# A change to a kernel

A Trainium2 kernel in raw Bass. Each change is traced through the code before it is run; then its result is given, and at the end why.

## The inputs

From the reference program:

~~~python
kernel_name = 'mk_decoder_postln_d1_seqx_r8_0bf160'
~~~

The reference program's inputs, by name, type and shape:

~~~text
x: float32 [8, 128, 512]
ctx_4096: float32 [8, 128, 512]
mask_1x1xSxS2_ff0: float32 [1, 1, 128, 128]
L0_xattn_q_proj_w: float32 [4096, 512]
L0_xattn_k_proj_w: float32 [1024, 512]
L0_xattn_v_proj_w: float32 [1024, 512]
L0_xattn_o_proj_w: float32 [512, 4096]
L0_xattn_q_norm_w: float32 [128]
L0_xattn_k_norm_w: float32 [128]
L0_ffn_gate_w: float32 [513, 3]
L0_ffn_gate_b: float32 [3]
L0_ffn_w1: float32 [3, 512, 512]
L0_ffn_b1: float32 [3, 512]
L0_ffn_w2: float32 [3, 512, 512]
L0_ffn_b2: float32 [3, 512]
~~~

## The kernel

This version passes the check below. Parts that the changes do not touch are left out, as marked.

~~~python
from contextlib import ExitStack
import concourse.bass as bass
from concourse import mybir
F32 = mybir.dt.float32
F32R = mybir.dt.float32r
ACT = mybir.ActivationFunctionType
ALU = mybir.AluOpType
AX = mybir.AxisListType.X
P = 128
B = 8
D = 512
KT = D // P
T = B * P
HALF_T = T // 2
G = 8
R = 4
# ... lines 17 to 20 left out
E = 3
VIS = int(P * 0.3)
EPS = 1e-5
NT = G * B
# ... lines 25 to 31 left out
        self.eng, self.sem, self.base, self.n = eng, sem, 0, 0
# ... lines 33 to 36 left out
class Semaphores:
    def __init__(self, sem):
# ... lines 39 to 67 left out
        self.x_hi_done = sem("x_hi_done")
        self.x_lo_done = sem("x_lo_done")
# ... lines 70 to 73 left out
        self.wo_lo_done = sem("wo_lo_done")
        self.wo_used = sem("wo_used")
        self.q_done = sem("q_done")
# ... lines 77 to 81 left out
        self.s_done = sem("s_done")
# ... lines 83 to 106 left out
        self.g_sub = sem("g_sub")
        self.g_exp = sem("g_exp")
        self.picked = sem("picked")
        self.choice_out = sem("choice_out")
        self.choice_saved = sem("choice_saved")
        self.pattern = sem("pattern")
        self.bias_dma = sem("bias_dma")
        self.bias_hi_done = sem("bias_hi_done")
        self.bias_done = sem("bias_done")
        self.pre_done = sem("pre_done")
        self.act_done = sem("act_done")
        self.hidden = sem("hidden")
# ... lines 119 to 138 left out
def after(eng, sem, value):
    if not isinstance(value, int) or value > 0:
        eng.wait_ge(sem, value)
def build(nc, x_nat, x_cols, x_rows, ctx_t, mask, wq_t, wkv_t, wo_t, qn_w, kn_w,
          gate_c, gate_last, gate_bias, w1, b1, w2, b2, out, q_dram, p_dram):
    with ExitStack() as stack:
        cur = [(nc.sbuf_base + 63) // 64 * 64]
        at = {}
        def sb(name, shape, dt=F32):
            size = 4
            for n in shape[1:]:
                size *= n
            at[name] = cur[0]
            t = nc.alloc_sbuf_tensor_at(name, shape, dt, offset=cur[0])
            cur[0] += (size + 31) // 32 * 32
            assert cur[0] <= nc.sbuf_usable_end, (name, cur[0])
            return t
        def bank(name):
            return stack.enter_context(nc.psum_tensor(name, [P, 512], F32))
        ident = sb("ident", [P, P])
# ... lines 159 to 163 left out
        ones = sb("ones", [P, 1])
# ... lines 165 to 173 left out
        owns = sb("owns", [P, 2, 2])
        sign = sb("sign", [P, 1])
# ... lines 176 to 189 left out
        wq_hi_a = sb("wq_hi_a", [P, 4, D], F32R)
        wq_lo_a = sb("wq_lo_a", [P, 4, D], F32R)
        k_t = sb("k_t", [P, G, T])
        v_all = sb("v_all", [P, B, G * P])
        at_ab = cur[0]
        cur[0] = at["v_all"]
        ctx_hl = sb("ctx_hl", [P, B, 2, 512], F32R)
        assert cur[0] == at_ab
        cur[0] = at["v_all"]
        ctx_raw = sb("ctx_raw", [P, B, 2, 512])
        wk_hi = sb("wk_hi", [P, KT, G * P], F32R)
        wk_lo = sb("wk_lo", [P, KT, G * P], F32R)
        wv_hi = sb("wv_hi", [P, KT, G * P], F32R)
        wv_lo = sb("wv_lo", [P, KT, G * P], F32R)
        at_k_only = cur[0]
        cur[0] = at["wk_lo"]
        wk_raw = sb("wk_raw", [P, KT, G * P])
        cur[0] = at["wv_lo"]
        wv_raw = sb("wv_raw", [P, KT, G * P])
# ... lines 209 to 219 left out
        sc_p = sb("sc_p", [P, CG, B])
        k_raw = sb("k_raw", [P, G, P])
        k_ss = sb("k_ss", [P, 2, G])
# ... lines 223 to 230 stand in the diff
            hl, m = ("hi", "lo")[n % 2], n // 2
            o = (m + 2) % KT
            wo_slots[o, hl] = sb(f"wo_{hl}{o}", [P, D], F32R)
# ... lines 234 to 250 left out
        def wq_slot(m):
            n = m % RING
            if n < 4:
                return wq_hi_a[:, n, :], wq_lo_a[:, n, :]
            return wq_b[n, "hi"][:], wq_b[n, "lo"][:]
        def wo_slot(m):
            n = m % RING
            return wo_slots[n, "hi"][:], wo_slots[n, "lo"][:]
        def over(name, where, shape, dt=F32, skip=0):
# ... lines 260 to 273 stand in the diff
        pick_b = [over("pick_pre", "blockmask", [P, P], F32R), over("pick_out", "raw", [P, P], F32R, 4 * E * D)]
        expert = [sb(f"expert{h}", [P, 2, KT], mybir.dt.int32) for h in range(2)]
        gt = [sb("gt0", [P, 62, 4]), over("gt1", "v_lo", [P, 62, 4])]
        assert at["gt0"] + 62 * 16 <= at["raw"] + 4 * 4 * D
        gates_t = [over("gates_t0", "q_b", [P, HALF_T]), over("gates_t1", "v_hi", [P, HALF_T])]
        tanh_a = [over("tanh_a0", "q_n", [P, D]), over("tanh_a1", "sx", [P, D])]
        gelu_a = [over("gelu_a0", "q_b", [P, D]), over("gelu_a1", "p_b", [P, D])]
        hid = [over("hid0", "mask_sb", [P, D]), over("hid1", "pt", [P, D])]
        ht_hi = [over("ht_hi0", "q_t", [P, KT, P], F32R), over("ht_hi1", "pt", [P, KT, P], F32R, 4 * D)]
        ht_lo = [over("ht_lo0", "q_t", [P, KT, P], F32R, 4 * D), over("ht_lo1", "pt_hi", [P, KT, P], F32R)]
        L_RAW, L_VS, L_RATIO, L_SUM, L_MAX, L_SUB, L_EXP, L_PROB = 0, 3, 5, 6, 9, 10, 13, 18
        L_MIN2, L_MAX2, L_GE2, L_PICK, L_TMP, L_TOP, L_VAL, L_COLS, L_SEL, L_D, L_COEF = 21, 23, 25, 27, 30, 32, 38, 40, 49, 58, 60
        pb = [bank(f"bank{i}") for i in range(8)]
# ... lines 287 to 294 left out
        PRE_BANKS = (1, 3)
        TURN_BANK = 5
        Y_BANKS = (0, 4)
        SLOTS = 2 * B
# ... lines 299 to 311 stand in the diff
            def load_kv(n):
                raw_w = (wk_raw, wv_raw)[n // 8]
                sp.dma_start(raw_w[:, n % 4, bass.ts(n // 4 % 2, 512)], wkv_t[n]).then_inc(s.kv_dma[n], 16)
            def load_ctx(i):
                sp.dma_start(ctx_raw[:, i, 1, :], ctx_t[i]).then_inc(s.ctx_dma[i], 16)
            def load_cols(i):
                after(sp, s.a_scores, i - 1)
                sp.dma_start(cols[:, i % 2, :], x_cols[i]).then_inc(s.cols_dma[i % 2], 16)
            def load_rows(i):
                after(sp, s.a_msg, i - 1)
                sp.dma_start(rows[:, i % 2, :], x_rows[i]).then_inc(s.rows_dma[i % 2], 16)
            def load_x(half):
                c = slice(256 * half, 256 * half + 256)
                sp.dma_start(x1[:, :, c], x_nat[:, :, c].rearrange("b c l -> c b l")).then_inc(s.x_dma[half], 16)
# ... lines 326 to 340 left out
            ):
                sp.dma_start(dst, src).then_inc(s.const_dma, 16)
# ... lines 343 to 357 left out
            def load_wq(m):
                after(sp, s.wq_lo_done, m - 1)
                sp.dma_start(raw[:, m % 2, :], wq_t[m]).then_inc(s.wq_dma[m % 2], 16)
            def load_wo(m):
                after(sp, s.wo_lo_done, m - 1)
                sp.dma_start(raw[:, 2 + m % 2, :], wo_t[m]).then_inc(s.wo_dma[m % 2], 16)
            def q_out(t):
                n = t % 2
                sp.wait_ge(s.q_blocked, t + 1)
                after(sp, s.q_in_dma[n], 16 * NB * (t // 2))
                sp.dma_start(q_dram[n], q_b[:]).then_inc(s.q_out_dma[n], 16)
            def q_in(t):
                n = t % 2
                sp.wait_ge(s.q_out_dma[n], 16 * (t // 2 + 1))
                after(sp, s.s_done, t - 1)
                blocks = q_dram[n].rearrange("(i c) (j f) -> j c i f", i=NB, j=NB)
                for j in range(NB):
                    sp.dma_start(q_t[NR * j:NR * j + NR, n], blocks[j]).then_inc(s.q_in_dma[n], 16)
            def p_out(t):
                n = t % 2
                sp.wait_ge(s.p_blocked, t + 1)
                after(sp, s.p_in_dma[n], 16 * NB * (t // 2))
                sp.dma_start(p_dram[n], p_b[:]).then_inc(s.p_out_dma[n], 16)
            def p_in(t):
                n = t % 2
                sp.wait_ge(s.p_out_dma[n], 16 * (t // 2 + 1))
                after(sp, s.p_lo_done, t - 1)
                blocks = p_dram[n].rearrange("(i c) (j f) -> j c i f", i=NB, j=NB)
                for j in range(NB):
                    sp.dma_start(pt[NR * j:NR * j + NR, n].rearrange("p (i f) -> p i f", i=NB),
                                 blocks[j]).then_inc(s.p_in_dma[n], 16)
# ... lines 389 to 394 stand in the diff
            load_wo(0)
            load_wo(1)
# ... lines 397 to 403 left out
            q_in(2)
            q_out(3)
# ... lines 406 to 411 stand in the diff
                    load_wo(3)
                if j == 1 and 0 < g < G - 1:
                    load_wq(4 * g + 6)
                if j == 2 and g < G - 1:
# ... lines 416 to 418 left out
                if j == 3 and g < G - 1:
                    load_wo(4 * g + 4)
                if j == 4 and g < G - 1:
                    load_wo(4 * g + 5)
                if j == 4 and g < G - 2:
                    load_wq(4 * g + 8)
                if j == 5 and g < G - 2:
                    load_wq(4 * g + 9)
                if j == 6 and g < G - 1:
                    load_wo(4 * g + 6)
                if j == 7 and g < G - 1:
                    load_wo(4 * g + 7)
                p_in(i)
                if i + 4 < NT:
# ... lines 433 to 460 stand in the diff
            sp.wait_ge(s.store, 16 * B)
        @block.gpsimd
        def _(pool):
# ... lines 464 to 467 left out
            link(pool.memset(ident[:], 1.0))
            keep(ident[:], ALU.is_equal, 0, [[-1, P]], 1)
# ... lines 470 to 473 left out
            pool.memset(ones[:], 1.0)
# ... lines 475 to 478 left out
            def split(hi, lo, raw, hi_done, lo_done, n):
                shape = list(raw.shape)
                unit = ones[:] if len(shape) == 2 else ones[:].unsqueeze(1)
                pool.tensor_tensor(hi, raw, unit.to_broadcast(shape), ALU.mult).then_inc(hi_done, 1)
                pool.wait_ge(hi_done, n + 1)
                pool.tensor_tensor(lo, raw, hi, ALU.subtract).then_inc(lo_done, 1)
# ... lines 485 to 496 left out
            def keys_rsqrt(i):
                pool.wait_ge(s.k_mean, i + 1)
                rsqrt(k_rstd[:], k_ms[:], G).then_inc(s.k_rsqrt, 1)
# ... lines 500 to 503 left out
            def split_wq(m):
                pool.wait_ge(s.wq_dma[m % 2], 16 * (m // 2 + 1))
                if m >= RING:
                    g, k = (m - RING) // KT, (m - RING) % KT
                    if k == KT - 1:
                        pool.wait_ge(s.q_done, B * g + B)
                    else:
                        pool.wait_ge(s.wq_used, 3 * g + k + 1)
                hi, lo = wq_slot(m)
                split(hi, lo, raw[:, m % 2, :], s.wq_hi_done, s.wq_lo_done, m)
            def split_wo(m):
# ... lines 515 to 521 left out
                hi, lo = wo_slot(m)
# ... lines 523 to 559 left out
            def split_ff(first, end):
                for n in range(first, end):
                    w, e, k = FF[n]
                    c = bass.ts(e, D)
                    pool.wait_ge(s.ff_dma[n], 16)
                    split(w_hi[w, k][:, c], w_lo[w, k][:, c], w_raw[w, k][:, c], s.ff_hi_done, s.ff_lo_done, n)
            for i in range(NT):
                g, j = i // B, i % B
                last = g == G - 1
                if i + 3 < NT:
# ... lines 570 to 593 left out
                if j == 5 and not last:
                    split_wo(4 * g + 4)
                if j == 6 and not last:
# ... lines 597 to 615 stand in the diff
        def _(act):
            def copy(dst, src):
                return act.activation(dst, src, ACT.Copy)
            def split_kv(first, end):
                for n in range(first, end):
                    act.wait_ge(s.kv_dma[n], 16)
                    hi, raw_w = ((wk_hi, wk_raw), (wv_hi, wv_raw))[n // 8]
                    cols_ = bass.ts(n // 4 % 2, 512)
                    copy(hi[:, n % 4, cols_], raw_w[:, n % 4, cols_]).then_inc(s.kv_hi_done, 1)
# ... lines 625 to 627 left out
            def square_keys(n, i, half):
                act.wait_ge(s.k_projected, n + 1)
                after(act, s.k_mean, i - 1)
                after(act, s.k_squared, n)
                for c in range(4):
                    ins = act.activation(junk[:, bass.ts(c, P)], pb[K_BANKS[i % 2][half]][:, bass.ts(c, P)], ACT.Square,
                                         accum_out=k_ss[:, i % 2, 4 * half + c:4 * half + c + 1])
                ins.then_inc(s.k_squared, 1)
            def save_keys(i, half):
# ... lines 637 to 639 left out
                act.activation(k_t[:, 4 * half:4 * half + 4, bass.ts(i, P)], pb[5][:].rearrange("p (g t) -> p g t", g=4),
                               ACT.Copy, scale=wqk[:, 0:1]).then_inc(s.k_saved, 1)
            def save_values(i):
                act.wait_ge(s.v_done, 2 * B - 1 if i == B - 2 else 2 * i + 2)
                for half in range(2):
# ... lines 645 to 651 stand in the diff
            square_keys(0, 0, 0)
            split_kv(6, 8)
            self_exp(1)
# ... lines 655 to 676 left out
            def square_q(t):
                act.wait_ge(s.q_done, t + 1)
                after(act, s.q_mean, t - 1)
# ... lines 680 to 697 left out
            def save_p(t):
                act.wait_ge(s.p_in_dma[t % 2], 16 * NB * (t // 2 + 1))
                after(act, s.pv_done, t)
                copy(pt_hi[:], pt[:, t % 2, :]).then_inc(s.p_hi_done, 1)
            def save_attention(t):
                act.wait_ge(s.pv_done, t + 1)
                after(act, s.o_done, t)
                copy(at_hi[:], pb[PV_BANK][:].rearrange("p (h t) -> p h t", h=R)).then_inc(s.at_hi_done, 1)
            def row_sum(b):
                act.wait_ge(s.ln_out, B + b + 1)
                act.wait_ge(s.q_squared, NT)
# ... lines 709 to 719 left out
            for i in range(NT):
# ... lines 721 to 732 left out
                if i >= NT - 3:
                    if i == NT - 3:
                        act.wait_ge(s.v_lo_done, 2 * G)
# ... lines 736 to 741 left out
            def save_gates(half):
                act.wait_ge(s.gates_done, half + 1)
                copy(gates_t[half][0:2 * E, :], pb[GATE_BANKS[half]][0:2 * E, :]).then_inc(s.gates_saved, 1)
# ... lines 745 to 747 left out
            def save_choice(half):
                act.wait_ge(s.choice_out, half + 1)
                copy(gt[half][:, L_SEL:L_SEL + 9, :], pb[SMALL_BANKS[half]][:, 16:52].rearrange("p (r b) -> p r b", r=9)).then_inc(s.choice_saved, 1)
            def activate(n):
# ... lines 752 to 754 left out
                after(act, s.hidden, n - 1)
                src = pb[PRE_BANKS[n % 2]][:]
# ... lines 757 to 759 left out
            def save_hidden(n):
                act.wait_ge(s.h_turned, n + 1)
                after(act, s.y_done, n - 1)
                copy(ht_hi[n % 2][:], pb[TURN_BANK][:].rearrange("p (m t) -> p m t", m=KT)).then_inc(s.hid_hi_done, 1)
# ... lines 764 to 774 left out
            for n in range(SLOTS):
# ... lines 776 to 779 left out
                if n == 0:
                    save_gates(1)
                if n + 2 < SLOTS:
# ... lines 783 to 789 stand in the diff
            link = Chain(dve, s.dve_link)
            def rest(lo, raw, hi):
                return dve.tensor_tensor(lo, raw, hi, ALU.subtract)
            def split_kv(first, end):
                for n in range(first, end):
                    dve.wait_ge(s.kv_hi_done, n + 1)
                    hi, lo, raw_w = ((wk_hi, wk_lo, wk_raw), (wv_hi, wv_lo, wv_raw))[n // 8]
                    cols_ = bass.ts(n // 4 % 2, 512)
                    rest(lo[:, n % 4, cols_], raw_w[:, n % 4, cols_], hi[:, n % 4, cols_]).then_inc(s.kv_lo_done, 1)
            def key_means(i):
                dve.wait_ge(s.k_squared, 3 if i == 0 else 2 * i + 2)
                after(dve, s.k_rsqrt, i)
                dve.tensor_scalar(k_ms[:], k_ss[:, i % 2, :], 1.0 / P, EPS, ALU.mult, ALU.add).then_inc(s.k_mean, 1)
            def norm_keys(i):
                dve.wait_ge(s.k_rsqrt, i + 1)
                after(dve, s.k_turned, 2 * i)
                for half in range(2):
                    g = slice(4 * half, 4 * half + 4)
                    ins = dve.tensor_tensor(k_raw[:, g, :], pb[K_BANKS[i % 2][half]][:].rearrange("p (g d) -> p g d", g=4),
                                            k_rstd[:, g].unsqueeze(2).to_broadcast([P, 4, P]), ALU.mult)
                ins.then_inc(s.k_normed, 1)
            def self_scores(i):
                dve.wait_ge(s.a_scores, i + 1)
                after(dve, s.a_probs_t, i)
                link(dve.tensor_tensor(block_p[:], pb[0][:].rearrange("p (g n) -> p g n", g=CG),
                                       blockmask[:].unsqueeze(1).to_broadcast([P, CG, P]), ALU.mult))
                dve.tensor_reduce(sc[:], block_p[:].rearrange("p g (l m) -> p g m l", m=B), AX,
                                  ALU.add).then_inc(s.a_extracted, 1)
                dve.wait_ge(s.a_extracted, i + 1)
                link(dve.tensor_reduce(sc_max[:], sc[:], AX, ALU.max))
                dve.tensor_tensor(sc_sub[:], sc[:], sc_max[:].unsqueeze(2).to_broadcast([P, CG, B]),
                                  ALU.subtract).then_inc(s.a_sub, 1)
            def self_probs(i):
# ... lines 823 to 826 left out
                dve.tensor_tensor(block_p[:].rearrange("p g (l m) -> p g l m", m=B),
                                  sc_p[:].unsqueeze(2).to_broadcast([P, CG, GL, B]),
                                  blockmask[:].rearrange("p (l m) -> p l m", m=B).unsqueeze(1).to_broadcast([P, CG, GL, B]),
                                  ALU.mult).then_inc(s.a_probs, 1)
# ... lines 831 to 834 left out
            def add_messages(i):
# ... lines 836 to 839 left out
                dve.scalar_tensor_tensor(out=xs, in0=xs, scalar=2.0, in1=pb[2][:].rearrange("p (l n) -> p n l", n=B),
                                         op0=ALU.mult, op1=ALU.add).then_inc(s.a_added, 1)
# ... lines 842 to 850 left out
            dve.scalar_tensor_tensor(out=wqk[:], in0=qn_c[:], scalar=HEAD_SCALE, in1=kn_c[:],
                                     op0=ALU.mult, op1=ALU.mult).then_inc(s.wqk_done, 1)
            dve.tensor_scalar(gate_hl[:, :, 0, :], gate_raw[:], 1.0, None, ALU.mult).then_inc(s.gate_hi_done, 1)
            dve.wait_ge(s.gate_hi_done, 1)
            rest(gate_hl[:, :, 1, :], gate_raw[:], gate_hl[:, :, 0, :]).then_inc(s.gate_lo_done, 1)
# ... lines 856 to 875 left out
            def ln_first(half):
# ... lines 877 to 879 left out
                b = slice(4 * half, 4 * half + 4)
                dve.tensor_scalar(ve[:, b], mv[:, b, 1], EPS, None, ALU.add).then_inc(s.ln_var, 1)
# ... lines 882 to 887 left out
            def ln_stats(b):
                link(dve.bn_stats(bn[:, b, :], x1[:, b, :]))
                link(dve.bn_aggr(mv[:, b, :], bn[:, b, :]))
                dve.tensor_scalar(ve[:, b:b + 1], mv[:, b, 1:2], EPS, None, ALU.add).then_inc(s.ln_var, 1)
            def ln_apply(n, b):
                dve.wait_ge(s.ln_rstd, n)
                dve.tensor_scalar(x1[:, b, :], x1[:, b, :], mv[:, b, 0:1], rstd[:, b:b + 1],
# ... lines 895 to 902 stand in the diff
            for b in range(6, B):
                ins = dve.bn_stats(bn[:, b, :], x1[:, b, :])
            link(ins)
            ln_first(1)
            def mean_q(t):
                dve.wait_ge(s.q_squared, t + 1)
                after(dve, s.q_rsqrt, t - 1)
                dve.tensor_scalar(q_ms[:, t % 2, :], q_ss[:, t % 2, :], 1.0 / P, EPS, ALU.mult, ALU.add).then_inc(s.q_mean, 1)
            def norm_q(t):
                dve.wait_ge(s.q_rsqrt, t + 1)
                after(dve, s.q_blocked, t)
# ... lines 914 to 916 left out
                dve.tensor_tensor(q_n[:].rearrange(heads, h=R), pb[Q_BANKS[t % 2]][:].rearrange(heads, h=R),
                                  q_rstd[:, t % 2, :].unsqueeze(2).to_broadcast([P, R, P]), ALU.mult).then_inc(s.q_normed, 1)
            def block_q(t):
                dve.wait_ge(s.q_normed, t + 1)
# ... lines 921 to 929 stand in the diff
                ln_apply(2, b)
            for t in range(3):
                for b in (2 * t + 2, 2 * t + 3):
                    save_lo(0, b, x_hi, x_lo, X_BANKS[b])
# ... lines 934 to 936 left out
            def scores(t):
                dve.wait_ge(s.s_done, t + 1)
                after(dve, s.p_blocked, t)
                dve.tensor_tensor(sx[:], pb[0][:].rearrange("p (i k) -> p i k", i=NB), mask_sb[:],
                                  ALU.add).then_inc(s.s_masked, 1)
            def row_max(t):
                dve.wait_ge(s.s_masked, t + 1)
                dve.tensor_reduce(neg_max[:], sx[:], AX, ALU.max, negate=True).then_inc(s.s_max, 1)
# ... lines 945 to 947 left out
            def block_probs(t):
                dve.wait_ge(s.p_normed, t + 1)
                after(dve, s.p_out_dma[(t - 1) % 2], 16 * ((t + 1) // 2))
                dve.transpose(out=p_b[:].rearrange("p (j i r) -> p i j r", j=NB, i=NB),
                              in_=sx[:].rearrange("p i (j c) -> p i j c", j=NB)).then_inc(s.p_blocked, 1)
            def p_rest(t):
                dve.wait_ge(s.p_hi_done, t + 1)
                rest(pt_lo[:], pt[:, t % 2, :], pt_hi[:]).then_inc(s.p_lo_done, 1)
            def add_o(t):
                b = t % B
                dve.wait_ge(s.o_done, t + 1)
                dve.tensor_tensor(x1[:, b, :], x1[:, b, :], pb[4][:], ALU.add).then_inc(s.o_added, 1)
            def attention_rest(t):
                dve.wait_ge(s.at_hi_done, t + 1)
                rest(at_lo[:], pb[PV_BANK][:].rearrange("p (h t) -> p h t", h=R), at_hi[:]).then_inc(s.at_lo_done, 1)
# ... lines 963 to 967 left out
            for i in range(NT):
# ... lines 969 to 973 left out
                if i + 3 < NT:
# ... lines 975 to 988 left out
                if i >= NT - 3:
                    x2_rest(i - NT + 3)
# ... lines 991 to 996 left out
            def over_e(half, n, copies):
                return gt[half][:, n, :].unsqueeze(1).to_broadcast([P, copies, 4])
            def split_bias():
                dve.wait_ge(s.bias_dma, 32)
# ... lines 1001 to 1015 stand in the diff
                parts = small[:, GATE_COL:GATE_COL + 8 * E].rearrange("p (b i e) -> p i e b", b=4, i=2)
                dve.wait_ge(s.means, half + 1)
                dve.wait_ge(s.gates_turned, half + 1)
                link(dve.tensor_scalar(row(g, L_VS), small[:, 4:8], 1e-8, None, ALU.add))
                link(dve.reciprocal(row(g, L_VS + 1), row(g, L_VS)))
                link(dve.tensor_tensor(row(g, L_RATIO), small[:, 0:4], row(g, L_VS + 1), ALU.mult))
                link(dve.tensor_tensor(rows_(g, L_RAW, L_RAW + E), gw_last[:].unsqueeze(2).to_broadcast([P, E, 4]),
                                       over_e(g, L_RATIO, E), ALU.mult))
                link(dve.tensor_tensor(rows_(g, L_SUM, L_SUM + E), parts[:, 0], rows_(g, L_RAW, L_RAW + E), ALU.add))
                link(dve.tensor_tensor(rows_(g, L_RAW, L_RAW + E), parts[:, 1], rows_(g, L_SUM, L_SUM + E), ALU.add))
                link(dve.tensor_tensor(rows_(g, L_SUM, L_SUM + E), rows_(g, L_RAW, L_RAW + E),
                                       gb_sb[:].unsqueeze(2).to_broadcast([P, E, 4]), ALU.add))
                link(dve.tensor_reduce(row(g, L_MAX), by_batch(g, L_SUM, L_SUM + E), AX, ALU.max))
                dve.tensor_tensor(rows_(g, L_SUB, L_SUB + E), rows_(g, L_SUM, L_SUM + E), over_e(g, L_MAX, E),
                                  ALU.subtract).then_inc(s.g_sub, 1)
            def pick(half):
                g = half
                dve.wait_ge(s.g_exp, half + 1)
                link(dve.tensor_reduce(row(g, L_EXP + E), by_batch(g, L_EXP, L_EXP + E), AX, ALU.add))
                link(dve.reciprocal(row(g, L_EXP + E + 1), row(g, L_EXP + E)))
                link(dve.tensor_tensor(rows_(g, L_PROB, L_PROB + E), rows_(g, L_EXP, L_EXP + E), over_e(g, L_EXP + E + 1, E), ALU.mult))
# ... lines 1037 to 1048 left out
                cols_ = gt[g][:, L_COLS:L_COLS + 9, :].rearrange("p (r n) b -> p r n b", n=3)
# ... lines 1050 to 1052 left out
                dve.tensor_tensor(cols_, cols_, pat[:, 1].unsqueeze(3).to_broadcast([P, 3, 3, 4]),
                                  ALU.add).then_inc(s.picked, 1)
# ... lines 1055 to 1072 left out
            def hidden(n):
# ... lines 1074 to 1078 left out
                if second:
                    link(dve.scalar_tensor_tensor(out=tanh_a[1][:], in0=tanh_a[1][:], scalar=1.0, in1=src,
                                                  op0=ALU.add, op1=ALU.mult))
                    dve.scalar_tensor_tensor(out=hid[1][:], in0=tanh_a[1][:], scalar=gt[half][:, L_SEL + 3, c:c + 1],
                                             in1=gelu_a[1][:], op0=ALU.mult, op1=ALU.add).then_inc(s.hidden, 1)
                else:
                    dve.tensor_tensor(hid[0][:], tanh_a[0][:], gelu_a[0][:], ALU.add).then_inc(s.hidden, 1)
            def hidden_rest(n):
                dve.wait_ge(s.hid_hi_done, n + 1)
                src = pb[TURN_BANK][:].rearrange("p (m t) -> p m t", m=KT)
                rest(ht_lo[n % 2][:], src, ht_hi[n % 2][:]).then_inc(s.hid_lo_done, 1)
            def add_y(n):
# ... lines 1091 to 1094 left out
                dve.scalar_tensor_tensor(out=x1[:, b, :], in0=pb[Y_BANKS[n % 2]][:],
                                         scalar=gt[b // 4][:, L_COEF + second, b % 4:b % 4 + 1],
                                         in1=x1[:, b, :], op0=ALU.mult, op1=ALU.add).then_inc(s.y_added, 1)
# ... lines 1098 to 1124 left out
            for n in range(SLOTS):
# ... lines 1126 to 1129 left out
                    hidden(n + 2)
                if n == 2:
                    logits(1)
# ... lines 1133 to 1139 stand in the diff
                    ln_stats(n // 2 - 1)
                if n > 2 and n % 2:
                    ln_apply(11 + n // 2 - 1, n // 2 - 1)
# ... lines 1143 to 1147 left out
        def _(pe):
            def three(out_ap, pairs):
                n = 3 * len(pairs)
                i = 0
                for w_hi, w_lo, m_hi, m_lo in pairs:
                    for w, m in ((w_hi, m_hi), (w_hi, m_lo), (w_lo, m_hi)):
                        ins = pe.matmul(out_ap, w, m, start=(i == 0), stop=(i == n - 1))
                        i += 1
                return ins
            def project(hi, lo, i, half, bank_, first):
                for k in range(KT):
                    if first:
                        pe.wait_ge(s.kv_lo_done, first + k)
                    tok, out_c = bass.ts(k, P), bass.ts(half, 512)
                    pe.matmul(pb[bank_][:], ctx_hl[:, i, 0, tok], hi[:, k, out_c], start=(k == 0), stop=False)
                    pe.matmul(pb[bank_][:], ctx_hl[:, i, 0, tok], lo[:, k, out_c], start=False, stop=False)
                    ins = pe.matmul(pb[bank_][:], ctx_hl[:, i, 1, tok], hi[:, k, out_c], start=False, stop=(k == KT - 1))
# ... lines 1165 to 1231 left out
            def turn_x2(b):
                pe.wait_ge(s.ln_out, B + b + 1)
                if b == 1:
                    pe.wait_ge(s.x_lo_done, B + 1)
                elif b == 2:
                    pe.wait_ge(s.q_normed, NT - 1)
                elif b > 2:
                    pe.wait_ge(s.x_lo_done, B + b - 1)
                for k in range(KT):
                    ins = pe.transpose(pb[X2_BANKS[b]][:, bass.ts(k, P)], x1[:, b, bass.ts(k, P)], ident[:])
                ins.then_inc(s.x_turned, 1)
            def queries(t):
                g, b = t // B, t % B
                if t == 0:
                    pe.wait_ge(s.x_lo_done, 3)
                elif t == 1:
                    pe.wait_ge(s.x_lo_done, 4)
# ... lines 1249 to 1263 stand in the diff
            def scores(t):
                g, b = t // B, t % B
                pe.wait_ge(s.q_in_dma[t % 2], 16 * NB * (t // 2 + 1))
                if t:
                    pe.wait_ge(s.s_masked, t)
                else:
                    pe.wait_ge(s.x_lo_done, 7)
                for i in range(NB):
                    ins = pe.matmul(pb[0][:, bass.ts(i, P)], q_t[:, t % 2, i, :], k_t[:, g, bass.ts(b, P)],
                                    start=True, stop=True)
                ins.then_inc(s.s_done, 1)
# ... lines 1275 to 1283 left out
            def project_out(t):
                g, b = t // B, t % B
                pe.wait_ge(s.at_lo_done, t + 1)
                after(pe, s.o_added, t)
                for h in range(R):
                    if b == 0:
                        pe.wait_ge(s.wo_lo_done, R * g + h + 1)
                    hi, lo = wo_slot(R * g + h)
# ... lines 1292 to 1307 left out
            for i in range(NT):
# ... lines 1309 to 1316 left out
                if i + 4 < NT:
                    queries(i + 4)
                if i >= NT - 3:
                    turn_x2(i - NT + 3)
            def gates(half):
                pe.wait_ge(s.gate_lo_done, 1)
                pe.wait_ge(s.x_lo_done, B + 4 + 4 * half)
# ... lines 1324 to 1334 stand in the diff
                pe.wait_ge(s.row_sums, 4 + 4 * half)
                if half:
                    pe.wait_ge(s.x_lo_done, 2 * B)
                pe.matmul(small[:, 0:4], text_mean[:], row_abs[:, b], start=True, stop=True)
                pe.matmul(small[:, 4:8], vis_mean[:], row_abs[:, b], start=True, stop=True).then_inc(s.means, 1)
            def turn_gates(half):
                pe.wait_ge(s.gates_saved, half + 1)
                for b in range(4):
                    n = GATE_COL + 2 * E * b
                    ins = pe.transpose(pb[SMALL_BANKS[half]][:, n:n + 2 * E], gates_t[half][0:2 * E, bass.ts(b, P)],
                                       ident[0:2 * E, 0:2 * E])
# ... lines 1346 to 1354 left out
                pe.wait_ge(s.picked, b // 4 + 1)
                e = pe.value_load(expert[b // 4][0:1, second, b % 4:b % 4 + 1], min_val=second, max_val=1 + second)
                first_column[n] = pe.snap(e * D)
# ... lines 1358 to 1377 stand in the diff
                after(pe, s.hid_lo_done, n)
                for m in range(KT):
                    ins = pe.transpose(pb[TURN_BANK][:, bass.ts(m, P)], hid[n % 2][:, bass.ts(m, P)], ident[:])
                ins.then_inc(s.h_turned, 1)
            def output(n):
                c = bass.ds(first_column[n], D)
                out_ap = pb[Y_BANKS[n % 2]][:]
# ... lines 1385 to 1391 stand in the diff
                        pe.wait_ge(s.ff_lo_done, max(ff_index[1, e, m] for e in range(E)) + 1)
                    hi, lo = w_hi[1, m][:, c], w_lo[1, m][:, c]
                    pe.matmul(out_ap, ht_hi[n % 2][:, m, :], hi, start=False, stop=False)
                    pe.matmul(out_ap, ht_lo[n % 2][:, m, :], hi, start=False, stop=False)
                    ins = pe.matmul(out_ap, ht_hi[n % 2][:, m, :], lo, start=False, stop=(m == KT - 1))
# ... lines 1397 to 1415 left out
            for n in range(SLOTS):
# ... lines 1417 to 1421 left out
                if n == 0:
                    gates(1)
# ... lines 1424 to 1430 stand in the diff
    import concourse.bacc as bacc
    from concourse.bass_utils import run_bass_kernel_spmd as run
    a = {n: np.asarray(v) for n, v in inputs.items()}
# ... lines 1434 to 1436 left out
    arrays = {
# ... lines 1438 to 1442 left out
        "wq_t": a["L0_xattn_q_proj_w"].reshape(G, R * P, KT, P).transpose(0, 2, 3, 1).reshape(G * KT, P, R * P),
        "wkv_t": np.stack([w2t(w)[:, k, half] for w in (wk, wv) for half in range(2) for k in range(KT)]),
        "wo_t": a["L0_xattn_o_proj_w"].T.reshape(G * R, P, D),
# ... lines 1446 to 1459 left out
~~~

## The check

Each version is built for the chip and then run in the instruction-level simulator with its race detector on. The run must end, and the outputs must be finite and agree with the reference within bounds. A version can fail by a data race, a semaphore race, a deadlock, NaN or inf, wrong values, a read of memory that it has not written, or a refusal by the build. The simulator fills memory that was never written with NaN and refuses most reads of bytes that still belong to an earlier tile.

## Change 1, to the kernel above

~~~diff
--- before.py
+++ after.py
@@ -223,8 +223,8 @@
         k_ms = sb("k_ms", [P, G])
         k_rstd = sb("k_rstd", [P, G])
         cur[0] = at_ab
-        x_hi = sb("x_hi", [P, KT, T], F32R)
-        x_lo = sb("x_lo", [P, KT, T], F32R)
+        x_hi = sb("x_hi", [P, B, KT, P], F32R)
+        x_lo = sb("x_lo", [P, B, KT, P], F32R)
         assert cur[0] == at["wv_hi"]
         wq_b, wo_slots = {}, {}
         for n in range(2 * KT):
@@ -260,14 +260,15 @@
             cur[0] = at[where] + skip
             return sb(name, shape, dt)
         W1_ORDER = (3, 4, 5, 6, 0, 1, 2, 7)
+        W2_ORDER = (0, 3, 1, 4, 2, 5, 6, 7)
         w_hi, w_lo, w_raw = {}, {}, {}
-        for w, where, order in ((0, "wq_hi_a", W1_ORDER), (1, "x_hi", tuple(range(2 * KT)))):
+        for w, where, order in ((0, "wq_hi_a", W1_ORDER), (1, "x_hi", W2_ORDER)):
             for k in range(KT):
                 w_hi[w, k] = over(f"w{w}_hi{k}", where, [P, E * D], F32R, 4 * E * D * order[2 * k])
                 w_lo[w, k] = over(f"w{w}_lo{k}", where, [P, E * D], F32R, 4 * E * D * order[2 * k + 1])
                 w_raw[w, k] = over(f"w{w}_raw{k}", where, [P, E * D], F32, 4 * E * D * order[2 * k + 1])
-        x2_hi = over("x2_hi", "v_all", [P, KT, T], F32R)
-        x2_lo = sb("x2_lo", [P, KT, T], F32R)
+        x2_hi = over("x2_hi", "v_all", [P, B, KT, P], F32R)
+        x2_lo = sb("x2_lo", [P, B, KT, P], F32R)
         bias = over("bias", "raw", [P, E * D], F32R)
         bias_raw = over("bias_raw", "raw", [P, E * D])
         bias_hi = over("bias_hi", "q_n", [P, D])
@@ -299,13 +300,16 @@
         s = Semaphores(lambda name: stack.enter_context(nc.semaphore(name)))
         N_CONST_DMA = 5 + R
         block = stack.enter_context(nc.Block())
-        FF = [(0, e, k) for k in range(2) for e in range(E)] + [(0, 0, 3)]
-        EARLY = len(FF)
-        FF += [(0, e, 2) for e in range(E)] + [(0, 1, 3)]
-        FF += [(1, e, k) for k in range(2) for e in range(E)] + [(0, 2, 3)]
+        FF = [(0, 0, 0), (0, 1, 0), (0, 2, 0), (0, 0, 1), (0, 1, 1), (1, 0, 0), (1, 1, 0), (0, 2, 1), (1, 2, 0), (0, 0, 3)]
+        FF += [(1, e, 1) for e in range(E)] + [(0, e, 2) for e in range(E)] + [(0, 1, 3), (0, 2, 3)]
         FF += [(1, e, k) for k in range(2, KT) for e in range(E)]
         ff_index = {wek: n for n, wek in enumerate(FF)}
-        FF_EARLY = {24: (0, 24), 32: (1, 24), 40: (2, 32), 48: (3, 48), 53: (4, 48), 56: (5, 56), 57: (6, 56)}
+        FF_LOADS = {24: (0,), 32: (1,), 40: (2,), 48: (3,), 53: (4,), 54: (5,), 55: (6,), 56: (7,), 57: (8,), 58: (9,),
+                    59: (10, 11), 60: (12, 13), 61: (14, 15), 62: (16,), 63: (17, 18)}
+        FF_SPLITS = {25: (0,), 33: (1,), 41: (2,), 49: (3,), 54: (4,), 55: (5,), 56: (6,), 57: (7,), 59: (8,),
+                     60: (9, 10), 61: (11, 12), 62: (13, 14), 63: (15, 16)}
+        FF_FREE = {0: (24, 0), 1: (24, 0), 2: (32, 0), 3: (48, 0), 4: (48, 0), 5: (0, 58), 6: (0, 59), 7: (56, 0),
+                   8: (0, 60), 9: (56, 56), 10: (0, 61), 11: (0, 62), 12: (0, 63), 13: (0, 64), 16: (60, 64), 17: (64, 64)}
         LAST = G * B - 1
         @block.sync
         def _(sp):
@@ -389,6 +393,9 @@
             def load_ff(first, end):
                 for n in range(first, end):
                     w, e, k = FF[n]
+                    scored, projected = FF_FREE.get(n, (0, 0))
+                    after(sp, s.s_done, scored)
+                    after(sp, s.q_done, projected)
                     sp.dma_start(w_raw[w, k][:, bass.ts(e, D)], (w1, w2)[w][e, k * P:(k + 1) * P, :]).then_inc(s.ff_dma[n], 16)
             load_wq(0)
             load_wq(1)
@@ -406,6 +413,8 @@
             for i in range(NT):
                 g, j = i // B, i % B
                 p_out(i)
+                for n in FF_LOADS.get(i, ()):
+                    load_ff(n, n + 1)
                 if i == 0:
                     load_wo(2)
                 if i == 1:
@@ -433,28 +442,13 @@
                     q_out(i + 4)
                 if i + 3 < NT:
                     q_in(i + 3)
-                if i in FF_EARLY:
-                    n, steps = FF_EARLY[i]
-                    sp.wait_ge(s.s_done, steps)
-                    if n == EARLY - 1:
-                        sp.wait_ge(s.q_done, NT - B)
-                    load_ff(n, n + 1)
                 if i == NT - 4:
-                    sp.wait_ge(s.q_done, NT)
-                    sp.wait_ge(s.s_done, NT - 4)
-                    load_ff(EARLY, EARLY + 4)
                     sp.wait_ge(s.wo_lo_done, 4 * G)
                     for w, b_w in ((0, b1), (1, b2)):
                         flat = b_w.rearrange("(a e) f -> a (e f)", a=1)
                         sp.dma_start(bias_raw[2 * w:2 * w + 2, :], flat.to_broadcast([2, E * D])).then_inc(s.bias_dma, 16)
-                if i == NT - 3:
-                    load_ff(EARLY + 4, EARLY + 7)
-                if i == NT - 2:
-                    load_ff(EARLY + 7, EARLY + 10)
-            sp.wait_ge(s.s_done, NT)
-            load_ff(EARLY + 10, EARLY + 13)
             sp.wait_ge(s.o_done, NT - B)
-            load_ff(EARLY + 13, len(FF))
+            load_ff(19, len(FF))
             for b in range(B):
                 sp.wait_ge(s.ln_out, 2 * B + b + 1)
                 sp.dma_start(out[b], x1[:, b, :]).then_inc(s.store, 16)
@@ -597,19 +591,17 @@
                     split_wo(4 * g + 5)
                 if j == 7 and not last:
                     split_v(g + 1, 0)
-                if i - 1 in FF_EARLY:
-                    split_ff(FF_EARLY[i - 1][0], FF_EARLY[i - 1][0] + 1)
+                for n in FF_SPLITS.get(i, ()):
+                    split_ff(n, n + 1)
                 if last and j >= 3:
-                    if j >= 4:
-                        split_ff(2 * j - 1, 2 * j + 1)
                     ln_rsqrt(3 + j - 3, j - 3)
-            split_ff(15, 16)
+            split_ff(17, 18)
             ln_rsqrt(8, 5)
-            split_ff(16, 17)
+            split_ff(18, 19)
             ln_rsqrt(9, 6)
-            split_ff(17, 18)
+            split_ff(19, 20)
             ln_rsqrt(10, 7)
-            split_ff(18, len(FF))
+            split_ff(20, len(FF))
             for b in range(B):
                 ln_rsqrt(11 + b, b)
         @block.scalar
@@ -645,7 +637,7 @@
                     copy(v_all[:, i, bass.ts(half, 512)], pb[K_BANKS[i % 2][half]][:]).then_inc(s.v_saved, 1)
             def save_hi(n, b, hi, bank_):
                 act.wait_ge(s.x_turned, B * n + b + 1)
-                copy(hi[:, :, bass.ts(b, P)], pb[bank_][:].rearrange("p (k t) -> p k t", k=KT)).then_inc(s.x_hi_done, 1)
+                copy(hi[:, b], pb[bank_][:].rearrange("p (k t) -> p k t", k=KT)).then_inc(s.x_hi_done, 1)
             split_kv(0, 4)
             self_exp(0)
             split_kv(4, 6)
@@ -783,7 +775,7 @@
                     activate(n + 2)
                 if n == 2:
                     gate_exp(1)
-                if n == 4:
+                if n == 5:
                     save_choice(1)
         @block.vector
         def _(dve):
@@ -895,8 +887,7 @@
                                   ALU.subtract, ALU.mult).then_inc(s.ln_out, 1)
             def save_lo(n, b, hi, lo, bank_):
                 dve.wait_ge(s.x_hi_done, B * n + b + 1)
-                cols_ = bass.ts(b, P)
-                rest(lo[:, :, cols_], pb[bank_][:].rearrange("p (k t) -> p k t", k=KT), hi[:, :, cols_]).then_inc(s.x_lo_done, 1)
+                rest(lo[:, b], pb[bank_][:].rearrange("p (k t) -> p k t", k=KT), hi[:, b]).then_inc(s.x_lo_done, 1)
             norm_keys(B - 1)
             for b in range(4):
                 ln_apply(1, b)
@@ -921,9 +912,9 @@
                 after(dve, s.q_out_dma[(t - 1) % 2], 16 * ((t + 1) // 2))
                 dve.transpose(out=q_b[:].rearrange("p (j h r) -> p h j r", j=NB, h=R),
                               in_=q_n[:].rearrange("p (h j c) -> p h j c", h=R, j=NB)).then_inc(s.q_blocked, 1)
-            dve.tensor_reduce(owns[0:4, 0, :], ident[0:4, 0:4].rearrange("p (e i) -> p e i", i=2), AX, ALU.add)
-            link(dve.tensor_reduce(owns[0:4, 1, :], ident[0:4, 0:4].rearrange("p (e i) -> p i e", i=2), AX, ALU.add))
-            dve.tensor_tensor(sign[0:4, :], owns[0:4, 1, 0:1], owns[0:4, 1, 1:2], ALU.subtract)
+            dve.tensor_reduce(owns[:, 0, :], ident[:, 0:4].rearrange("p (e i) -> p e i", i=2), AX, ALU.add)
+            link(dve.tensor_reduce(owns[:, 1, :], ident[:, 0:4].rearrange("p (e i) -> p i e", i=2), AX, ALU.add))
+            dve.tensor_tensor(sign[:], owns[:, 1, 0:1], owns[:, 1, 1:2], ALU.subtract)
             save_lo(0, 0, x_hi, x_lo, X_BANKS[0])
             save_lo(0, 1, x_hi, x_lo, X_BANKS[1])
             for b in range(4, B):
@@ -1001,15 +992,15 @@
                 for e in range(E):
                     c = bass.ts(e, D)
                     after(dve, s.bias_done, e)
-                    dve.tensor_scalar(bias_hi[0:4, :].bitcast(F32R), bias_raw[0:4, c], sign[0:4, 0:1], None,
+                    dve.tensor_scalar(bias_hi[:].bitcast(F32R), bias_raw[:, c], sign[:, 0:1], None,
                                       ALU.mult).then_inc(s.bias_hi_done, 1)
                     dve.wait_ge(s.bias_hi_done, e + 1)
-                    dve.scalar_tensor_tensor(out=bias[0:4, c], in0=bias_raw[0:4, c], scalar=owns[0:4, 1, 1:2],
-                                             in1=bias_hi[0:4, :], op0=ALU.mult, op1=ALU.add).then_inc(s.bias_done, 1)
+                    dve.scalar_tensor_tensor(out=bias[:, c], in0=bias_raw[:, c], scalar=owns[:, 1, 1:2],
+                                             in1=bias_hi[:], op0=ALU.mult, op1=ALU.add).then_inc(s.bias_done, 1)
             def pick_rows():
                 for w in range(2):
-                    ins = dve.tensor_tensor(pick_b[w][0:4, :], owns[0:4, 0, w:w + 1].to_broadcast([4, P]),
-                                            ones[0:4, :].to_broadcast([4, P]), ALU.mult)
+                    ins = dve.tensor_tensor(pick_b[w][:], owns[:, 0, w:w + 1].to_broadcast([P, P]),
+                                            ones[:].to_broadcast([P, P]), ALU.mult)
                 ins.then_inc(s.bias_done, 1)
             def logits(half):
                 g, small = half, pb[SMALL_BANKS[half]]
@@ -1133,7 +1124,7 @@
                 if n == 3:
                     pick(1)
                     top_values(1)
-                if n == 5:
+                if n == 6:
                     coefficients(1)
                 if n and n % 2 == 0:
                     dve.wait_ge(s.y_added, n)
@@ -1249,15 +1240,14 @@
                 elif t < B:
                     pe.wait_ge(s.x_lo_done, t + 1)
                 after(pe, s.q_normed, t - 1)
-                tok = bass.ts(b, P)
                 for k in range(KT):
                     if b == 0:
                         pe.wait_ge(s.wq_lo_done, KT * g + k + 1)
                     hi, lo = wq_slot(KT * g + k)
                     bank_ = pb[Q_BANKS[t % 2]][:]
-                    pe.matmul(bank_, x_hi[:, k, tok], hi, start=(k == 0), stop=False)
-                    pe.matmul(bank_, x_hi[:, k, tok], lo, start=False, stop=False)
-                    ins = pe.matmul(bank_, x_lo[:, k, tok], hi, start=False, stop=(k == KT - 1))
+                    pe.matmul(bank_, x_hi[:, b, k, :], hi, start=(k == 0), stop=False)
+                    pe.matmul(bank_, x_hi[:, b, k, :], lo, start=False, stop=False)
+                    ins = pe.matmul(bank_, x_lo[:, b, k, :], hi, start=False, stop=(k == KT - 1))
                     if b == B - 1 and k < KT - 1:
                         ins.then_inc(s.wq_used, 1)
                 ins.then_inc(s.q_done, 1)
@@ -1324,11 +1314,11 @@
                 if half:
                     pe.wait_ge(s.at_lo_done, NT)
                 bank_ = pb[GATE_BANKS[half]][0:2 * E, :]
-                cols_ = bass.ts(half, HALF_T)
+                four = slice(4 * half, 4 * half + 4)
                 for k in range(KT):
                     w = gate_hl[:, k].rearrange("p i e -> p (i e)")
-                    pe.matmul(bank_, w, x2_hi[:, k, cols_], start=(k == 0), stop=False)
-                    ins = pe.matmul(bank_, w, x2_lo[:, k, cols_], start=False, stop=(k == KT - 1))
+                    pe.matmul(bank_, w, x2_hi[:, four, k, :], start=(k == 0), stop=False)
+                    ins = pe.matmul(bank_, w, x2_lo[:, four, k, :], start=False, stop=(k == KT - 1))
                 ins.then_inc(s.gates_done, 1)
             def means(half):
                 small, b = pb[SMALL_BANKS[half]], bass.ts(half, 4)
@@ -1358,20 +1348,20 @@
             def before_activation(n):
                 b = n // 2
                 c = bass.ds(first_column[n], D)
-                tok, out_ap = bass.ts(b, P), pb[PRE_BANKS[n % 2]][:]
+                out_ap = pb[PRE_BANKS[n % 2]][:]
                 if n == 0:
                     pe.wait_ge(s.bias_done, E + 1)
                 pe.wait_ge(s.x_lo_done, B + b + 1)
                 pe.wait_ge(s.choice_saved, b // 4 + 1)
                 after(pe, s.hidden, n - 1)
-                pe.matmul(out_ap, pick_b[0][0:4, :], bias[0:4, c], start=True, stop=False)
+                pe.matmul(out_ap, pick_b[0][:], bias[:, c], start=True, stop=False)
                 for k in range(KT):
                     if n < 2:
                         pe.wait_ge(s.ff_lo_done, max(ff_index[0, e, k] for e in range(E)) + 1)
                     hi, lo = w_hi[0, k][:, c], w_lo[0, k][:, c]
-                    pe.matmul(out_ap, x2_hi[:, k, tok], hi, start=False, stop=False)
-                    pe.matmul(out_ap, x2_lo[:, k, tok], hi, start=False, stop=False)
-                    ins = pe.matmul(out_ap, x2_hi[:, k, tok], lo, start=False, stop=(k == KT - 1))
+                    pe.matmul(out_ap, x2_hi[:, b, k, :], hi, start=False, stop=False)
+                    pe.matmul(out_ap, x2_lo[:, b, k, :], hi, start=False, stop=False)
+                    ins = pe.matmul(out_ap, x2_hi[:, b, k, :], lo, start=False, stop=(k == KT - 1))
                 ins.then_inc(s.pre_done, 1)
             def turn_hidden(n):
                 pe.wait_ge(s.hidden, n + 1)
@@ -1385,7 +1375,7 @@
                 if n == 1:
                     pe.wait_ge(s.o_added, NT)
                 after(pe, s.y_added, n - 1)
-                pe.matmul(out_ap, pick_b[1][0:4, :], bias[0:4, c], start=True, stop=False)
+                pe.matmul(out_ap, pick_b[1][:], bias[:, c], start=True, stop=False)
                 pe.wait_ge(s.hid_lo_done, n + 1)
                 for m in range(KT):
                     if n < 2:
@@ -1424,7 +1414,7 @@
                 if n == 2:
                     means(1)
                     turn_gates(1)
-                if n == 3:
+                if n == 4:
                     spread_choice(1)
 def kernel(**inputs):
     import numpy as np
~~~

### Trace

1. Hunks in order.
 - `x_hi`, `x_lo`: `[P, KT, T]` becomes `[P, B, KT, P]`, still 16384 B per partition each.
 - `W2_ORDER` permutes the second weight set over 6144 B slots from `x_hi`; `x2_hi`, `x2_lo` get the batch-major layout over `v_all`.
 - `FF` is reordered; `FF_LOADS`, `FF_SPLITS`, `FF_FREE` replace `FF_EARLY`.
 - Sync: `load_ff` waits on `s_done` and `q_done` per piece; inline waits go; the tail loads from 19.
 - Pool: splits follow `FF_SPLITS`, tail 17 onward.
 - ACT: `save_hi` layout; `save_choice(1)` moves from n=4 to 5.
 - DVE: `save_lo` layout; `owns`, `sign`, bias and `pick_b` go from 4 to 128 partitions; `coefficients(1)` moves from 5 to 6.
 - PE: new indices in `queries`, `gates`, `before_activation`; K=128 bias matmuls; `spread_choice(1)` moves from 3 to 4.

2. First weight set, offsets from `wq_hi_a`. `wq_hi_a` is 0–8192, `wq_lo_a` 8192–16384, and `k_t` group g starts at 16384+4096g. Raw data lands in the lo slot.
 - n=0 and 1: lo 24576–28672 is group 2, dead at `s_done` 24, which `FF_FREE` gives. Their hi bytes, 18432–22528, are groups 0 and 1.
 - n=2: lo 28672–30720, group 3, needs 32, given.
 - n=3, 4: lo 36864–40960, group 5, needs 48, given.
 - n=7: lo 40960–43008, group 6, needs 56, given.
 - n=9: lo 43008–45056, group 6; hi 12288–14336 is `wq_lo_a`. `(56, 56)` is given, and the removed code used `q_done` NT−B for this same piece.
 - n=13: `wq_hi_a`, waits `q_done` 64; 14 and 15 follow on the queue.
 - n=16: lo 45056–47104 is group 7, batches 0–3: `s_done` 60. n=17: batches 4–7: 64.
 Every piece waits for the last reader of its bytes.

3. Second set, offsets from `x_hi`: each batch of `x_hi` is 2048 B, `x_lo` starts at 16384, the ring from `wv_hi` at 32768. With `(0, 3, 1, 4, 2, 5, 6, 7)`, k=0 uses slots 0 and 3.
 - n=5: lo 18432 is `x_lo` batch 1, hi is `x_hi` batch 0. Query step 57 is the last reader, so `q_done` 58, given.
 - n=6, 8: `x_lo` batches 2, 3: 59, 60, given.
 - n=10, 11, 12: `x_lo` batches 4, 5, 6: 61, 62, 63, given.
 - n=18: lo 30720–32768 is `x_lo` batch 7, hi `x_hi` batch 6. It has no entry, but the queue passed `q_done` 64 at n=13.
 - n=19 on: at or past 32768, behind `sp.wait_ge(s.o_done, NT - B)`. The old code loaded the piece at 32768–34816 before that wait, so this is stricter.
 The hi halves are written by Pool after `ff_dma[n]`, which carries the same order.

4. Can the earlier waits lock the sync queue? At i=60, n=13 needs `q_done` 64 before `p_in(60)` is issued. PE issues `queries(63)` in its trip 59 through `queries(i + 4)`. Probabilities 59 were fetched in sync trip 59. `queries(63)` also needs `q_normed` 62, hence `block_q(60)` and store 59, issued in sync trip 55. At i=54, `q_done` 58 comes from PE trip 53; at i=59, 62 comes from trip 57. `s_done` 64 at i=63 is already implied by `p_out(63)` needing `p_blocked` 64. No cycle shows in printed lines; PE lines 1309–1316 are left out.

5. Pool follows the loads: load 53 to split 54 for n=4, 54 to 55 for n=5, 57 to 59 for n=8, 59 to 60 for n=10, 60 to 61 for n=12, 62 to 63 for n=16. Every split trails its load by at least one trip. Splits run 0, 1, ..., 23 in order, as `pool.wait_ge(hi_done, n + 1)` needs. PE waits use `ff_index`: set 0 gives 3, 8, 16, 18 and set 1 gives 9, 13, 21, 24, all following the new list.

6. Removed waits and the bias load. The bias DMA overwrites `raw`; the old `q_done` NT wait went with the block. At i=60, n=13 runs earlier in that same trip and waits 64, so the last `wq` splits are over; `wo_lo_done` 32 covers the other two rows. Order is retained.

7. The x layouts. `x_hi` batch 1 is now the second half of `wk_hi[:, 0]`, which the old batch 1 was not. Could key projection still read it? DVE runs `norm_keys(B - 1)` before `ln_apply(1, b)`, and its `k_rsqrt` 8 follows `k_squared` 16, both halves of the last keys. The normalised x comes after that, though the x transpose itself is left out. For `x2`, ACT waits `v_lo_done` 2·G before the first save, so all of `v_all` is dead whatever the order inside it.

8. `x2_hi[:, four, k, :]` is `[P, 4, 128]`: 512 moving columns at a step of 512 elements between batches, into 512 fp32 of one bank. The Trainium skill allows 128×512 moving and several dims after dim 0, and column 128·b+t is the old order.

9. Widened bias: does it read unwritten bytes? `ident[:, 0:4]` is a full identity, so `owns` and `sign` are exact zeros on rows 4–127. `bias_raw` gets DMA on rows 0–3 only. Rows 4–127 of its 6144 B hold `raw[:, 0..2]`, filled on all partitions by `load_wq(30)`, `load_wq(31)` and an even `load_wo`: finite weights, ordered before DVE by `bias_dma` 32 as in step 6. So `bias_hi` = w·0 and `bias` = w·0 + 0, zero. The bytes are read under a name whose own DMA wrote only four rows; the addresses are nevertheless written, and these are fixed raw allocations rather than pool tiles.

10. The K=128 product then adds zeros. `pick_b[0]` overwrites `blockmask`, whose printed readers are early and on DVE. `pick_b[1]` is at `raw`+6144, in row 3, dead after `wo_lo_done` 32. `bias_hi` covers `q_n`, written and read on DVE in printed lines; ACT reuses it only after `pre_done`. `sign` reads `owns[:, 1]` behind `link`.

11. Moved tail calls. Choice 1 is needed first by `before_activation(8)`. ACT saves it after trip 5, needing PE's `spread_choice(1)` in trip 4, which follows DVE `pick(1)` of trip 3. PE's call line is left out; ACT and DVE both run `n + 2`, and with the same lead PE needs the choice in trip 6. `coefficients(1)` in trip 6 precedes `add_y(8)`. No lock shows.

12. Weighing: no printed wait is short of its last reader, and each load precedes its split. The riskiest new access is rows 4–127 of `bias_raw`; the full-width `sp.dma_start(raw[:, m % 2, :], wq_t[m])` and its `wo` twin make it finite, and zeros in `owns` and `sign` cancel it. The forecast is a pass, with remaining doubt over that aliased read and left-out loop lines.

Verdict before the run: it passes the check (chance of passing: 77 in 100).

### Result

The version read memory that it had not written, or went out of bounds.

~~~text
RuntimeError: Attempt to read data for sbuf tensor bias_raw_165 (id: 122) accessed memory that's potentially conflicting with
  - raw_80 (line 152, 
~~~

## Trying a fix

The message refuses a read through `bias_raw` (`bias_raw_165`, id 122) because some of its bytes conflict with `raw` (`raw_80`, allocated at line 152); it is cut after that. `bias_raw` lies over `raw` and covers its first 3·2048 = 6144 bytes per partition. The two bias DMAs write `bias_raw[2 * w:2 * w + 2, :]`, so rows 0–3 only. The change widened the read in `split_bias` from `bias_raw[0:4, c]` to `bias_raw[:, c]`, so 124 rows still belong to `raw`. Step 9 saw this overlap but accepted it, since finite weights times zero vanish; ownership still fails. A repair must write rows 4–127 as `bias_raw` before `bias_dma` reaches 32. Extending the second DMA to rows 2–127 does so and keeps the full-width products. `owns`, `sign`, `bias_hi`, `bias` and `pick_b` are already written full width.

~~~diff
--- before.py
+++ after.py
@@ -447,5 +447,5 @@
                     for w, b_w in ((0, b1), (1, b2)):
                         flat = b_w.rearrange("(a e) f -> a (e f)", a=1)
-                        sp.dma_start(bias_raw[2 * w:2 * w + 2, :], flat.to_broadcast([2, E * D])).then_inc(s.bias_dma, 16)
+                        sp.dma_start(bias_raw[2 * w:(2, P)[w], :], flat.to_broadcast([(2, P - 2)[w], E * D])).then_inc(s.bias_dma, 16)
             sp.wait_ge(s.o_done, NT - B)
             load_ff(19, len(FF))
~~~

Rows 0–1 keep the first bias, rows 2–127 get the second, and rows 4–127 meet zeros in `sign` and `owns`. The destinations are disjoint, two increments of 16 still make 32, and no space is added. The wider DMA overwrites `raw` rows whose readers are the instructions that the existing waits already cover. A second fault behind the early stop, in the moved weight loads or tail calls, remains possible; a pass is likely. Chance of passing: 84 in 100.

The patched version passed the check.

The run confirms that the two DMAs now make every row belong to `bias_raw` before the full-width reads; the patched version was not run on a chip. Nothing of the change is undone; the second DMA writes 124 more rows. "A repair must write rows 4–127 as `bias_raw`" is too strong: reading `bias_raw` on rows 0–3 only and zeroing rows 4–127 of `bias` would also keep the full-width products (not run). That the existing waits cover every reader of `raw` rests partly on left-out lines: the allocation of `raw` and the end of `split_wo` are not printed.

## Why change 1 failed

The check refuses "most reads of bytes that still belong to an earlier tile", whatever their value. Before the change the reads of `bias_raw[0:4, c]` took exactly the rows loaded, which protected them.

By the code, a chip would not be harmed: the leftover weights are finite and `owns` and `sign` are zero there (not run on a chip). The repair mainly satisfies the check, and ends the reliance on leftover data.

The trace in hindsight. Step 9 reached the exact read and closed it wrongly: "the addresses are nevertheless written, and these are fixed raw allocations rather than pool tiles". It assumed, without checking, that ownership is tracked only for pool tiles. The check as stated makes no such exception.

The printed code had what was needed: `over("bias_raw", "raw", [P, E * D])` makes a new tensor at the address of `raw`. Counting rows written under the new name against rows read gives 4 against 128, on every schedule.

Step 9's value argument is right for the chip but does not answer the check. Step 12 listed the same read as the riskiest access and relied on the `raw` DMAs, which wrote under the old name. The load and split counts of steps 2, 3 and 5 hold on recount.

To carry over. When a change widens a read of a tensor laid over another's bytes, count the bytes (here whole partitions) written under the new name before that read; finite leftovers multiplied by zero keep the value right but do not satisfy this simulator's ownership check.
